# A change to a kernel

A Trainium2 kernel in raw Bass. Each change is traced through the code before it is run; then its result is given, and at the end why.

## The inputs

From the reference program:

~~~python
kernel_name = 'mk_seq_preln_d1_jaxref_r4_335a24'
~~~

The reference program's inputs, by name, type and shape:

~~~text
L0_attn_x: float32 [8, 1024, 256]
L0_attn_ln_g: float32 [256]
L0_attn_ln_b: float32 [256]
L0_attn_W_in: float32 [1024, 256]
L0_attn_conv_w: float32 [512, 4]
L0_attn_conv_b: float32 [512]
L0_attn_W_xp: float32 [48, 512]
L0_attn_W_dt: float32 [512, 16]
L0_attn_b_dt: float32 [512]
L0_attn_A_log: float32 [512, 16]
L0_attn_D: float32 [512]
L0_attn_W_out: float32 [256, 512]
L0_ffn_router_w: float32 [256, 8]
L0_ffn_router_b: float32 [8]
L0_ffn_we_gate: float32 [8, 256, 256]
L0_ffn_we_up: float32 [8, 256, 256]
L0_ffn_we_down: float32 [8, 256, 256]
~~~

## The kernel

This version passes the check below. Parts that the changes do not touch are left out, as marked.

~~~python
from contextlib import ExitStack
import numpy as np
import concourse.bass as bass
from concourse import mybir
F32 = mybir.dt.float32
U32 = mybir.dt.uint32
ALU = mybir.AluOpType
ACT = mybir.ActivationFunctionType
AX_X = mybir.AxisListType.X
P = 128
BATCH, SEQ, DM = 8, 1024, 256
DI, NS, TAPS, RANK = 512, 16, 4, 16
NE = 8
T = 512
NQ = BATCH * SEQ // T
QT = T // P
DC = DM // P
CC = DI // P
R = 4
G = NS // R
J = P // 32
UN = CC * G
EPS = 1e-5
CAP = NQ * T + P
ZERO_PAGE = NE * CAP
ROWS = ZERO_PAGE + P
RW = DM + 2
NOWHERE = 4.0 * NQ * T
LAST = 3 * NE - 2
NTH = 16
# ... lines 31 to 37 stand in the diff
class Batch:
    def __init__(self, q, before):
        self.q, self.b = q, q % 3
        self.ready = UN * (q + 1)
        self.nk = LAST if q == NQ - 1 else 2 * QT if q > 0 else 1
        self.tiles = before.tiles + before.nk if before else 0
        rows = [(k, t) for k in range(2) for t in range(QT)]
        a_slot = 2 if q >= NQ - 2 else 2
        self.scatter = {row: self.ready + SCATTER + n // a_slot for n, row in enumerate(rows)}
        self.swap = self.scatter[0, QT - 1]
        if q == NQ - 1:
            first = max(self.ready + TAIL_AT, before.at[-1] + 1)
            self.at = [first + k for k in range(self.nk)]
        elif q == NQ - 2:
            self.at = [self.ready + k for k in [18, 19, 21, 23, 24, 25, 26, 30]]
        else:
            self.at = [self.ready + k for k in TILE_AT[2 * QT - self.nk:]]
ALL = []
for q in range(NQ):
    ALL.append(Batch(q, ALL[-1] if ALL else None))
TILES = 2 * QT * NQ + NE - 1
assert ALL[-1].tiles + ALL[-1].nk == TILES
NT, NK = QT * NQ, LAST
BEGINS = {}
for g in ALL:
    for k in range(g.nk):
        assert g.at[k] not in BEGINS and g.at[k] > max(BEGINS, default=-99)
        BEGINS[g.at[k]] = g, k
TOTAL_SLOTS = ALL[-1].at[-1] + 9
def scattered(s):
    return [(g.q, k, t) for g in ALL for (k, t), at in g.scatter.items() if at == s]
def tiles_in(s, late=None):
# ... lines 70 to 98 stand in the diff
    return listed(MAKES, MAKES0, s, place)
def taken_in(s, place):
    return listed(TAKES, TAKES0, s, place)
TURNED, DOWN = [], []
for s in range(FIRST, TOTAL_SLOTS):
    for _ in tiles_in(s - 3, False):
        DOWN.append((s, len(TURNED)))
    for _ in tiles_in(s, False):
        TURNED.append((s, len(DOWN)))
RESULTS_BEFORE = [sum(d[0] < s for d in DOWN) for s, _ in TURNED]
TOKENS_BEFORE = [n for _, n in DOWN]
TOKENS_WITH = [sum(t[0] <= s for t in TURNED) for s, _ in DOWN]
LATE = len(TURNED)
RING = [item for s in range(FIRST, TOTAL_SLOTS) for place in range(5) for item in made_in(s, place)]
MADE = {item: k + 1 for k, item in enumerate(RING)}
TAKEN = {item: k + 1 for k, item in enumerate(RING)}
FIVE = sum(q == 0 and name[0] in "XUWPZ" or name == "D0" and q == 0 for q, name in RING)
assert all(q == 0 for q, _ in RING[:FIVE])
BANK = {item: k % 5 if k < FIVE else 0 for k, item in enumerate(RING)}
BEFORE = {}
for k, item in enumerate(RING):
    BEFORE[item] = next((o for o in reversed(RING[max(0, k - 5):k]) if BANK[o] == BANK[item]), None)
MADE_ALL, TAKEN_ALL = {}, {}
for q, name in RING:
    MADE_ALL[q, name[0]] = MADE[q, name]
    TAKEN_ALL[q, name[0]] = TAKEN[q, name]
def mamba_moe(nc, x, w_in, w_xp, w_dt, w_out, w_moe, chan, a_log, ln_gb, r_w, r_b, consts, out):
    with ExitStack() as ctx:
        def sb(name, shape, dt=F32):
            return ctx.enter_context(nc.sbuf_tensor(name, shape, dt))
        def ps(name, shape):
# ... lines 130 to 133 left out
        def lies(at, *shape):
            n, names = int(np.prod(shape)), "abcd"[:len(shape)]
            flat = arena[:, at:at + n]
# ... lines 137 to 140 left out
        d_conv = lies(2048, CC, TAPS, P)
        xnT = lies(4096, DC, T)
        ubuf = lies(5120, 2, T + TAPS - 1)
        dtb = lies(6150, 2, T)
        dtub = lies(7174, 2, T)
# ... lines 146 to 152 left out
        w_xp_s = sb("w_xp_s", [P, CC, RANK + 2 * NS])
        w_out_s = sb("w_out_s", [P, CC, DM])
        chan_s = sb("chan_s", [P, CC, TAPS + 3])
        a_s = sb("a_s", [P, UN, J])
        ln_s = sb("ln_s", [P, 2, DC])
        rw_s = sb("rw_s", [P, DC, NE])
        rb_s = sb("rb_s", [P, NE])
        const_s = sb("const_s", [P, 2 * P + 32 + 2 * NE + NT + NK])
        ident = const_s[:, 0:P]
        sumsel = const_s[:, P:P + 32]
        before = const_s[:, P + 32:2 * P + 32]
        ones = const_s[:, 2 * P + 32 + NE:2 * P + 33 + NE].to_broadcast([P, P])
        iota = const_s[:, 2 * P + 32:2 * P + 32 + NE]
        ones_e = const_s[:, 2 * P + 32 + NE:2 * P + 33 + NE]
        AT = 2 * P + 32 + 2 * NE
        rows_k = const_s[:, AT:AT + NT]
        iota_k = const_s[:, AT + NT:AT + NT + NK]
        lane = sb("lane", [P, 2])
        token = sb("token", [P, NT])
        nhalf = sb("nhalf", [P, QT])
        eps = sb("eps", [P, QT])
        one = sb("one", [P, QT])
        share = sb("share", [P, QT])
        mshare = sb("mshare", [P, QT])
        zero3 = sb("zero3", [P, TAPS - 1])
        d_skip = sb("d_skip", [P, CC, P])
        w_e = sb("w_e", [P, 2, DC * 2 * DM + 2 * DM])
        xs = sb("xs", [P, 3, QT, DM])
        xn_t = sb("xn_t", [P, QT * DM])
        xn = xn_t[:, :].rearrange("p (i d) -> p i d", d=DM)
        xfT = xn_t[:, :].rearrange("p (c t) -> p c t", t=T)
        total = sb("total", [P, 2, QT])
        square = sb("square", [P, 2, QT])
        rst = sb("rst", [P, 2, QT, 13])
# ... lines 187 to 193 stand in the diff
        xf = sb("xf", [P, 2, QT, RW])
        lg = sb("lg", [P, QT, NE])
        mx = sb("mx", [P, QT, 8])
        ix = sb("ix", [P, QT, 8], U32)
        gap = sb("gap", [P, QT, 2])
        wv = sb("wv", [P, 2, QT])
        hot = sb("hot", [P, 2, QT, NE])
        r5 = sb("r5", [P, QT + 2, NE])
        row2 = sb("row2", [P, 2, QT, NE])
        posf = sb("posf", [P, 2, QT])
        pos = sb("pos", [P, 2, 2, QT], U32)
        count_e = sb("count_e", [P, NE + 1])
        upto = sb("upto", [P, NE + 1])
        some = sb("some", [P, NE + 1])
        taken = sb("taken", [P, NE])
# ... lines 209 to 216 stand in the diff
        tb = sb("tb", [P, 3, LAST], U32)
        te_pad = sb("te_pad", [P, NE], U32)
        xt = sb("xt", [P, NX, RW])
        xT = sb("xT", [P, 2, DC, P])
        yt = sb("yt", [P, NY, DM])
        th = sb("th", [P, 2, DC, P])
        hT = sb("hT", [P, 2, DC, P])
        hT2 = b_bc[:, 0:2, 0:DM].rearrange("p b (c t) -> p b c t", t=P)
        nothing = sz[:, 0, 0, 0:RW]
        dA = ps("dA", [P, J, T])
        yps = ps("yps", [P, T])
        ring = ps("ring", [P, T])
        p_a = ps("p_a", [P, 2 * DM])
        p_g = ps("p_g", [P, 4, P])
        bc_d = nc.dram_tensor("bc_d", (2 * NS, T), F32, kind="Internal").ap()
        dt_d = nc.dram_tensor("dt_d", (2, 2, CC, P, T), F32, kind="Internal").ap()
        sorted_x = nc.dram_tensor("sorted_x", (ROWS, RW), F32, kind="Internal").ap()
        s_w = sem("s_w")
        s_w2 = sem("s_w2")
        s_init = sem("s_init")
        s_diag = sem("s_diag")
        s_a = sem("s_a")
        s_x = [sem(f"s_x{i}") for i in range(3)]
        s_tot = sem("s_tot")
        s_mean = [sem(f"s_mean{k}") for k in range(2)]
        s_sq = [sem(f"s_sq{k}") for k in range(2)]
        s_pow = [sem(f"s_pow{k}") for k in range(2)]
        s_rs = [sem(f"s_rs{k}") for k in range(2)]
        s_xs = sem("s_xs")
        s_xn = sem("s_xn")
        s_ring = sem("s_ring")
        s_ract = sem("s_ract")
# ... lines 249 to 252 left out
        s_dt = sem("s_dt")
        s_e = sem("s_e")
        s_s = sem("s_s")
        s_one = sem("s_one")
        s_l = sem("s_l")
        s_t = sem("s_t")
        s_sp = sem("s_sp")
        s_sub = sem("s_sub")
# ... lines 261 to 290 left out
        s_xt = [sem(f"s_xt{i}") for i in range(NX)]
# ... lines 292 to 315 left out
        def wait(eng, s, value):
            if value > 0:
                eng.wait_ge(s, value)
# ... lines 319 to 333 left out
        def _(sp):
# ... lines 335 to 337 left out
                             (chan_s[:], chan), (w_in_s[:], w_in)):
                sp.dma_start(dst, src).then_inc(s_w, 16)
            for dst, src in ((w_xp_s, w_xp), (w_dt_s, w_dt), (a_s, a_log), (w_out_s, w_out), (rw_s, r_w), (rb_s, r_b)):
                sp.dma_start(dst[:], src).then_inc(s_w2, 16)
            sp.dma_start(xs[:, 1], x_v[1]).then_inc(s_x[1], 16)
            def load_x(q):
                wait(sp, s_x2w, 16 * (q - 2))
                wait(sp, s_xf, q - 2)
                sp.dma_start(xs[:, q % 3], x_v[q]).then_inc(s_x[q % 3], 16)
            def store_bc(q):
                wait(sp, s_ract, TAKEN[q, "P0"])
                for g in range(G):
                    wait(sp, s_b[g], 64 * q)
                    wait(sp, s_c[g], 64 * q)
                sp.dma_start(bc_d, xd[RANK:RANK + 2 * NS, :]).then_inc(s_bcw, 16)
            def load_b(q, g):
                wait(sp, s_bcw, 16 * q + 16)
                wait(sp, s_dbu, UN * q - G + g + 1)
                for r in range(R):
                    src = bc_d[R * g + r:R * g + r + 1, :].to_broadcast([32, T])
                    sp.dma_start(b_bc[32 * r:32 * r + 32, g, :], src).then_inc(s_b[g], 16)
            def load_c(q, g):
                used = UN * q - G + g + 1
                wait(sp, s_bcw, 16 * q + 16)
                wait(sp, s_m2, used)
                wait(sp, s_hp, used)
                if q % 2 == 1:
                    sp.wait_ge(s_last, UN * (q // 2) + UN - G + g + 1)
                for r in range(R):
                    src = bc_d[NS + R * g + r:NS + R * g + r + 1, :].to_broadcast([32, T])
                    sp.dma_start(c_bc[32 * r:32 * r + 32, g, :], src).then_inc(s_c[g], 16)
# ... lines 369 to 375 stand in the diff
                used = G * (CC * q + c - 1)
                sp.wait_ge(s_dtw[c % 2], 32 * (2 * q + c // 2 + 1))
                wait(sp, s_exp, J * used)
                wait(sp, s_dbu, used)
                for k, (dst, s) in enumerate(((rep_dt, s_rdt), (rep_dtu, s_rdtu))):
                    src = dt_d[q % 2, k, c].rearrange("(j d) t -> d j t", j=J)
                    for r in part:
                        sp.dma_start(dst[32 * r:32 * r + 32, c % 2], src).then_inc(s[c % 2], 16)
            def store_x2(q):
                wait(sp, s_ract, TAKEN_ALL[q, "O"])
                sp.dma_start(out_v[q], xs[:, q % 3]).then_inc(s_x2w, 16)
            def tile_row(eng, g, k):
                return eng.value_load(tb[0:1, g.b, k:k + 1], min_val=0, max_val=ZERO_PAGE)
            def load_tile(g, k):
                v = g.tiles + k
                if k == 0:
                    scattered_all(sp, 0, g.q)
                    scattered_all(sp, 1, g.q)
                    sp.wait_ge(s_te, g.q + 1)
                    if g.q == NQ - 1:
                        sp.wait_ge(s_zero, 16 * (NE + 1))
                wait(sp, s_add, 16 * (v - NX + 1))
                at = tile_row(sp, g, k)
                sp.dma_start(xt[:, v % NX, :], sorted_x[bass.ds(at, P), :]).then_inc(s_xt[v % NX], 16)
            chosen = {}
            def load_expert(g, k):
                v = g.tiles + k
                sp.wait_ge(s_te, g.q + 1)
                e = chosen[v] = sp.value_load(te[0:1, g.b, k:k + 1], min_val=0, max_val=NE - 1)
                wait(sp, s_tg, v - 1)
                sp.dma_start(w_e[:, v % 2, 0:DC * 2 * DM],
                             w_moe[bass.ds(e, 1), :, 0:DC * 2 * DM].rearrange("a p n -> p (a n)")).then_inc(s_wgu[v % 2], 16)
            def load_down(g, k):
                v = g.tiles + k
                e = chosen.pop(v)
                wait(sp, s_td, v - 1)
                sp.dma_start(w_e[:, v % 2, DC * 2 * DM:DC * 3 * DM],
                             w_moe[bass.ds(e, 1), :, DC * 2 * DM:DC * 3 * DM].rearrange("a p n -> p (a n)")).then_inc(s_wdn[v % 2], 16)
            def no_tokens(e):
                sp.wait_ge(s_none, 2)
                if e < NE:
                    sp.wait_ge(s_pad, 1)
                    at = sp.value_load(te_pad[0:1, e:e + 1], min_val=0, max_val=ZERO_PAGE - T - P)
                    dst, n = sorted_x[bass.ds(at, T + P), :].rearrange("(k p) d -> p k d", p=P), (T + P) // P
                else:
                    dst, n = sorted_x[ZERO_PAGE:ROWS, :].rearrange("(k p) d -> p k d", p=P), 1
                sp.dma_start(dst, nothing.unsqueeze(1).to_broadcast([P, n, RW])).then_inc(s_zero, 16)
            def load_late(e):
                if e < 4:
                    sp.wait_ge(s_ring, max(MADE_ALL[NQ - 1, kind] for kind in "ZW"))
                elif e < 6:
                    sp.wait_ge(s_ring, MADE_ALL[NQ - 1, "D"])
                    sp.wait_ge(s_bcw, 16 * NQ)
                    for i in range(2):
                        sp.wait_ge(s_dtw[i], 64 * NQ)
                else:
                    sp.wait_ge(s_exp, J * (UN * NQ - G))
                    sp.wait_ge(s_dbu, UN * NQ - G)
                sp.dma_start(arena[:, 6 * DM * e:6 * DM * (e + 1)], w_moe[e]).then_inc(s_wall, 16)
            sp.wait_ge(s_init, 11)
            sp.wait_ge(s_w2, 96)
# ... lines 437 to 443 stand in the diff
                if n == 4 and 0 <= q - 1 < NQ:
                    store_x2(q - 1)
                if n == 4 and 2 <= q + 2 < NQ:
                    load_x(q + 2)
                for g, k in tiles_in(s - 1, False):
                    load_down(g, k)
                for g, k in tiles_in(s + 1):
                    load_tile(g, k)
                if q >= 0 and front and n >= 12:
                    load_b(q + 1, n - 12)
                if s == -12:
                    for g in range(G):
                        load_b(0, g)
                if q == NQ - 1 and n in (4, 5, 6, 7, 9, 10, 13, 14):
                    load_late((4, 5, 6, 7, 9, 10, 13, 14).index(n))
                if 0 <= q < NQ and n in (0, 4, 8):
                    load_rep(q, n // G + 1, (0, 1))
                if q >= 0 and front and n == 12 or s == -9:
                    load_rep(q + 1, 0, (0, 1))
                if 0 <= q < NQ and n - 1 in (0, 4, 8):
                    load_rep(q, (n - 1) // G + 1, (2, 3))
                if q >= 0 and front and n - 1 == 12 or s == -9:
                    load_rep(q + 1, 0, (2, 3))
                if n == 0 and 0 <= q < NQ:
                    load_c(q, G - 1)
                if front and n >= 13:
                    load_c(q + 1, n - 13)
                for g, k in tiles_in(s + 1, False):
                    load_expert(g, k)
                if q == NQ - 1:
                    for e, at in enumerate((11, 11, 12, 12, 13, 13, 14, 14, 15)):
                        if n == at:
# ... lines 476 to 479 left out
        def _(pe):
# ... lines 481 to 487 left out
            def in_proj(q, ch):
                name = f"U{ch}" if ch < CC else f"Z{ch - CC}"
                pe.wait_ge(s_ract, TAKEN_ALL[q, "X"])
# ... lines 491 to 493 left out
            def conv(q, c):
                if q == 0:
                    pe.wait_ge(s_diag, (TAPS + 1) * (c + 1))
                pe.wait_ge(s_ract, TAKEN[q, f"U{c}"])
# ... lines 498 to 500 left out
            def x_proj(q):
# ... lines 502 to 504 left out
                for c in range(CC):
                    last = pe.matmul(bank(q, "P0")[0:RANK + 2 * NS, :], w_xp_s[:, c, :], uc[:, q % 2, c, :], start=c == 0, stop=c == CC - 1)
                last.then_inc(s_ring, 1)
            def dt_proj(q, c):
                pe.wait_ge(s_ract, TAKEN[q, "P0"])
                pe.matmul(bank(q, f"D{c}"), w_dt_s[:, c * P:(c + 1) * P], xd[:], start=True, stop=True).then_inc(s_ring, 1)
            def out_proj(q, a):
                pe.wait_ge(s_yg, CC * (q + 1))
                pe.wait_ge(s_xs, q + 1)
                for i in range(2 * a, 2 * a + 2):
                    for c in range(CC):
# ... lines 516 to 524 left out
            def router(q):
                pe.wait_ge(s_ract, TAKEN_ALL[q, "F"])
# ... lines 527 to 548 left out
            def make(item):
                last = BEFORE[item]
                if last:
                    pe.wait_ge(s_ract, TAKEN[last])
# ... lines 553 to 557 left out
                if kind == "Z":
                    in_proj(q, CC + c)
# ... lines 560 to 563 left out
                if kind == "D":
# ... lines 565 to 573 left out
            def weigh(u):
# ... lines 575 to 578 left out
                if g == 0:
                    wait(pe, s_yg, CC * q + c)
                    pe.matmul(yps[:], d_skip[:, c, :], uc[:, q % 2, c, :], start=True, stop=False, skip_group_check=True)
# ... lines 582 to 597 left out
            def tile_transpose(g, k):
                v = g.tiles + k
                pe.wait_ge(s_xt[v % NX], 16 * (v // NX + 1))
                wait(pe, s_xv, v)
                wait(pe, s_yv, RESULTS_BEFORE[v])
                for c in range(DC):
                    last = pe.transpose(p_a[:, c * P:(c + 1) * P], xt[:, v % NX, c * P:(c + 1) * P], ident)
# ... lines 605 to 615 left out
            def late_transpose(g, k):
                v = g.tiles + k
                pe.wait_ge(s_xt[v % NX], 16 * (v // NX + 1))
# ... lines 619 to 622 left out
                for c in range(DC):
                    last = pe.transpose(dA[:, 2 + v % 2, c * P:(c + 1) * P], xt[:, v % NX, c * P:(c + 1) * P], ident)
                last.then_inc(s_ta, 1)
            expert = {}
            def late_gate_up(g, k):
# ... lines 628 to 631 left out
                if v == LATE:
                    pe.wait_ge(s_yg, CC * NQ)
# ... lines 634 to 683 left out
        def _(act):
            act.wait_ge(s_w, 80)
            act.wait_ge(s_init, 11)
            def decay_rates():
                act.wait_ge(s_w2, 96)
                act.activation(a_s[:], a_s[:], ACT.Exp).then_inc(s_a, 1)
                act.wait_ge(s_a, 1)
                act.activation(a_s[:], a_s[:], ACT.Copy, scale=-1.0).then_inc(s_a, 1)
                act.wait_ge(s_a, 2)
            def diagonals(c):
                for k in range(TAPS):
                    act.activation(d_conv[:, c, k, :], ident, ACT.Copy, scale=chan_s[:, c, k:k + 1]).then_inc(s_diag, 1)
                act.activation(d_skip[:, c, :], ident, ACT.Copy, scale=chan_s[:, c, TAPS + 2:TAPS + 3]).then_inc(s_diag, 1)
# ... lines 697 to 712 left out
            def squares(k, q):
# ... lines 714 to 717 left out
                for i in range(QT):
                    last = act.activation(unread[:, i, 0:DM], xs[:, q % 3, i, :], ACT.Square, bias=rst[:, k, i, 11:12], accum_out=square[:, k, i:i + 1])
                last.then_inc(s_sq[k], 1)
            def norm_x(q):
                act.wait_ge(s_rs[0], q + 1)
                for i in range(QT):
                    last = act.activation(xn[:, i, :], xs[:, q % 3, i, :], ACT.Identity, scale=rst[:, 0, i, 5:6], bias=rst[:, 0, i, 7:8])
                last.then_inc(s_xn, 1)
                act.wait_ge(s_xn, q + 1)
                for i in range(QT):
                    last = act.activation(xs[:, q % 3, i, :], xs[:, q % 3, i, :], ACT.Identity, scale=rst[:, 0, i, 8:9], bias=rst[:, 0, i, 9:10])
                last.then_inc(s_xs, 1)
            def norm_x2(q):
                act.wait_ge(s_rs[1], q + 1)
                for i in range(QT):
                    last = act.activation(xf[:, q % 2, i, 0:DM], xs[:, q % 3, i, :], ACT.Identity, scale=rst[:, 1, i, 1:2], bias=rst[:, 1, i, 3:4])
                last.then_inc(s_xf, 1)
                act.wait_ge(s_tables, 5)
                act.activation(xf[:, q % 2, :, DM + 1].bitcast(U32), token[:, QT * q:QT * q + QT], ACT.Copy).then_inc(s_token, 1)
            def take_u(q, c):
                v = CC * q + c
                if v >= 2:
                    act.wait_ge(s_ring, MADE[(v - 2) // CC, f"W{(v - 2) % CC}"])
                head = zero3[:] if q % 2 == 0 else halo[:, c, :]
                act.activation(ubuf[:, c % 2, 0:TAPS - 1], head, ACT.Copy).then_inc(s_halo, 1)
                act.wait_ge(s_halo, v + 1)
                if q % 2 == 0:
                    act.activation(halo[:, c, :], bank(q, f"U{c}")[:, T - TAPS + 1:T], ACT.Copy)
                act.activation(ubuf[:, c % 2, TAPS - 1:], bank(q, f"U{c}"), ACT.Copy).then_inc(s_ract, 1)
            def take_conv(q, c):
                wait(act, s_yg, CC * (q - 2) + c + 1)
                act.activation(uc[:, q % 2, c, :], bank(q, f"W{c}"), ACT.Identity, bias=chan_s[:, c, TAPS:TAPS + 1]).then_inc(s_ract, 1)
            def take_z(q, c):
                if q >= 2:
                    act.wait_ge(s_ring, MADE_ALL[q - 2, "O"])
                act.activation(sz[:, q % 2, c, :], bank(q, f"Z{c}"), ACT.Copy).then_inc(s_ract, 1)
            def take_xd(q):
                wait(act, s_bcw, 16 * q)
                n = RANK + 2 * NS
                act.activation(xd[0:n, :], bank(q, "P0")[0:n, :], ACT.Copy).then_inc(s_ract, 1)
            def take_dt(q, c):
                wait(act, s_dtw[c % 2], 32 * (2 * q + c // 2))
# ... lines 760 to 776 stand in the diff
            def silu_z(q):
                act.wait_ge(s_ract, TAKEN_ALL[q, "Z"])
                act.activation(sz[:, q % 2], sz[:, q % 2], ACT.Silu).then_inc(s_sz, 1)
            def take(item):
                q, name = item
                if name == "SU":
                    return silu_u(q)
                if name == "SZ":
                    return silu_z(q)
                if name[0] == "E":
                    return exp_abs(q, int(name[1]))
                if name[0] == "L":
                    return log_one(q, int(name[1]))
                act.wait_ge(s_ring, MADE[item])
                kind, c = name[0], int(name[1])
                if kind == "X":
                    if q >= 1:
                        act.wait_ge(s_ring, MADE_ALL[q - 1, "Z"])
                    act.activation(xnT[:, c, :], bank(*item), ACT.Identity,
                                   scale=ln_s[:, 0, c:c + 1], bias=ln_s[:, 1, c:c + 1]).then_inc(s_ract, 1)
                if kind == "U":
                    take_u(q, c)
                if kind == "W":
                    take_conv(q, c)
                if kind == "Z":
                    take_z(q, c)
                if kind == "P":
                    take_xd(q)
                if kind == "D":
                    take_dt(q, c)
                if kind == "O":
# ... lines 808 to 811 left out
                    last.then_inc(s_ract, 1)
                if kind == "F":
                    if q + 2 < NQ:
                        act.wait_ge(s_ring, MADE_ALL[q + 2, "X"])
                    act.activation(xfT[:, c, :], ring[:], ACT.Copy).then_inc(s_ract, 1)
                if kind == "R":
                    wait(act, s_lg, LG * q)
                    act.activation(lg[:], ring[:, 0:QT * NE].rearrange("p (i e) -> p i e", e=NE), ACT.Copy).then_inc(s_ract, 1)
                if kind == "K":
                    wait(act, s_state, q)
                    act.activation(r5[:], ring[:, 0:(QT + 2) * NE].rearrange("p (i e) -> p i e", e=NE), ACT.Copy).then_inc(s_ract, 1)
            def decay(u, j):
# ... lines 824 to 826 left out
                if u == 0:
                    act.wait_ge(s_ract, TAKEN[RING[FIVE - 1]])
# ... lines 829 to 831 left out
                act.activation(dA[:, j, :], rep_dt[:, c % 2, j, :], ACT.Exp, scale=a_s[:, n, j:j + 1]).then_inc(s_exp, 1)
# ... lines 833 to 838 left out
            def keep3(u):
# ... lines 840 to 845 left out
                act.activation(hs[:, u % 3, 3, T - 1:T], carry[:, n, 3:4], ACT.Copy, scale=c_bc[:, n % G, T - 1:T]).then_inc(s_last, 1)
            def gap_exp(q):
                act.wait_ge(s_gap, q + 1)
                act.activation(gap[:, :, 1], gap[:, :, 0], ACT.Exp).then_inc(s_ge, 1)
# ... lines 850 to 859 left out
            def take_y(g, k):
# ... lines 861 to 864 left out
                wait(act, s_add, 16 * (v - NY + 1))
                act.activation(yt[:, v % NY, :], p_a[:, DM:2 * DM], ACT.Copy, scale=xt[:, v % NX, DM:DM + 1]).then_inc(s_yv, 1)
# ... lines 867 to 871 left out
            def tanh(g, k):
# ... lines 873 to 875 left out
                act.activation(th[:, v % 2], gate(g, v), ACT.Tanh, scale=0.5).then_inc(s_tanh, 1)
# ... lines 877 to 934 left out
        def _(dve):
            def tables():
                dve.wait_ge(s_w, 80)
                dve.tensor_reduce(lane[:, 0:1], before, AX_X, ALU.add).then_inc(s_tables, 1)
                dve.tensor_scalar(r5[:, QT, :], iota, float(CAP), None, ALU.mult).then_inc(s_tables, 1)
                dve.tensor_scalar(r5[:, QT + 1, :], iota, 0.0, None, ALU.mult).then_inc(s_tables, 1)
                dve.wait_ge(s_tables, 1)
                dve.tensor_scalar(lane[:, 1:2], lane[:, 0:1], -1.0, float(P - 1), ALU.mult, ALU.add).then_inc(s_tables, 1)
                dve.wait_ge(s_tables, 4)
                dve.tensor_scalar(token[:], rows_k, lane[:, 1:2], None, ALU.add).then_inc(s_tables, 1)
                dve.tensor_scalar(past[:, :, NE + 1], rows_k[:, 0:LAST], 1.0, None, ALU.mult).then_inc(s_tables, 1)
            def scan(u, j):
                q, n = u // UN, u % UN
                first = q % 2 == 0
                init = 0.0 if first else carry[:, n, j:j + 1]
# ... lines 950 to 952 left out
                if not first:
                    dve.wait_ge((s_carry01, s_carry01, s_carry2, s_carry3)[j], UN * (q // 2) + n + 1)
                return dve.tensor_tensor_scan(out_ap, dA[:, j, :], hs[:, u % 3, j, :], init, ALU.mult, ALU.add)
            def unit_first(u):
# ... lines 957 to 962 left out
                dve.tensor_tensor(hs[:, u % 3, 0:2], dA[:, 0:2], c_bc[:, g, :].unsqueeze(1).to_broadcast([P, 2, T]),
                                  ALU.mult).then_inc(s_m01, 1)
# ... lines 965 to 968 left out
            def unit_last(u):
# ... lines 970 to 972 left out
                dve.tensor_tensor(hs[:, u % 3, 2], dA[:, 2], c_bc[:, g, :], ALU.mult).then_inc(s_m2, 1)
            def gated(q, c):
                dve.wait_ge(s_ymm, UN * q + G * (c + 1))
                dve.wait_ge(s_sz, q + 1)
                dve.tensor_tensor(sz[:, q % 2, c, :], yps[:], sz[:, q % 2, c, :], ALU.mult).then_inc(s_yg, 1)
            def route(q):
# ... lines 979 to 984 left out
                dve.wait_ge(s_ract, TAKEN[q, "R0"])
# ... lines 986 to 994 left out
            def weights(q):
# ... lines 996 to 1003 left out
                then(dve.tensor_scalar(wv[:, 0], e, 1.0, 2.0, ALU.add, ALU.mult))
                then(dve.reciprocal(w0, wv[:, 0]))
                then(dve.tensor_tensor(wv[:, 1], w0, e, ALU.mult))
            def place(q):
# ... lines 1008 to 1014 left out
                dve.wait_ge(s_ract, TAKEN[q, "K0"])
                dve.wait_ge(s_init, 11)
                dve.wait_ge(s_tables, 6)
                a = step_of(dve.tensor_tensor(row2[:], hot[:], r5[:, 0:QT, :].unsqueeze(1).to_broadcast([P, 2, QT, NE]), ALU.mult))
                b = step_of(dve.tensor_tensor(full[:, :, 1:NTH], r5[:, QT + 1, :].unsqueeze(2).to_broadcast([P, NE, NTH - 1]),
                                              rows_k[:, 0 if last else 1:NTH - 1 if last else NTH].unsqueeze(1).to_broadcast([P, NE, NTH - 1]),
# ... lines 1021 to 1024 left out
                a2 = step_of(dve.tensor_reduce(posf[:], row2[:], AX_X, ALU.add))
                dve.wait_ge(s_place, b)
                c = step_of(dve.tensor_reduce(count_e[:, 1:NE + 1], full[:, :, 1:NTH], AX_X, ALU.add))
# ... lines 1028 to 1031 left out
                e = step_of(dve.tensor_tensor_scan(upto[:], ones_e.to_broadcast([P, NE + 1]), count_e[:], 0.0, ALU.mult, ALU.add))
                dve.wait_ge(s_place, e)
                f = step_of(dve.tensor_tensor(past[:, 0:nk, 0:NE + 1], upto[:].unsqueeze(1).to_broadcast([P, nk, NE + 1]),
                                              iota_k[:, 0:nk].unsqueeze(2).to_broadcast([P, nk, NE + 1]), ALU.is_le))
                g5 = step_of(dve.scalar_tensor_tensor(base[:, 1:NE + 1], upto[:, 0:NE], -float(P), head[:], ALU.mult, ALU.add))
# ... lines 1037 to 1040 left out
                dve.tensor_reduce(tef[:, 0:nk], past[:, 0:nk, 1:NE], AX_X, ALU.add).then_inc(s_past, 1)
# ... lines 1042 to 1045 left out
                k = step_of(dve.tensor_tensor(past[:, 0:nk], past[:, 0:nk], step[:].unsqueeze(1).to_broadcast([P, nk, NE + 2]), ALU.mult))
                dve.wait_ge(s_place, j)
                dve.scalar_tensor_tensor(r5[:, QT + 1, :], taken[:], -float(P), r5[:, QT + 1, :], ALU.mult, ALU.add).then_inc(s_state, 1)
                dve.tensor_copy(te[:, g.b, 0:nk], tef[:, 0:nk])
                dve.wait_ge(s_place, k)
                m = step_of(dve.tensor_reduce(tbf[:, 0:nk], past[:, 0:nk], AX_X, ALU.add))
# ... lines 1052 to 1054 left out
            def activate(g, k):
                v = g.tiles + k
                dve.wait_ge(s_tanh, v + 1)
                dve.scalar_tensor_tensor(th[:, v % 2], th[:, v % 2], 1.0, gate(g, v), ALU.add, ALU.mult).then_inc(s_ga, 1)
# ... lines 1059 to 1063 left out
                dve.tensor_tensor(hT[:, v % 2], th[:, v % 2], up(g, v), ALU.mult).then_inc(s_h, 1)
            for s in range(FIRST, TOTAL_SLOTS):
# ... lines 1066 to 1084 left out
                if tail and n == 0:
                    gated(q - 1, CC - 1)
# ... lines 1087 to 1091 left out
        def _(pool):
# ... lines 1093 to 1104 left out
            def deviation(k, q):
# ... lines 1106 to 1114 left out
                then(col(12), square[:, k], share[:], ALU.mult)
                then(col(0), col(12), eps[:], ALU.add)
                then(col(1), col(0), nhalf[:], ALU.pow)
                if k == 1:
                    pool.tensor_tensor(col(3), col(11), col(1), ALU.mult).then_inc(s_rs[k], 1)
                    return
                then(col(9), col(11), col(1), ALU.mult)
                then(col(8), col(1), one[:], ALU.add)
                then(col(4), col(1), col(1), ALU.mult)
                then(col(6), col(4), col(12), ALU.mult)
                then(col(10), col(6), eps[:], ALU.add)
                then(col(3), col(10), nhalf[:], ALU.pow)
                pool.tensor_tensor(col(5), col(1), col(3), ALU.mult)
                pool.tensor_tensor(col(7), col(9), col(3), ALU.mult).then_inc(s_rs[k], 1)
            def mean(k, q):
                if k == 0:
                    pool.wait_ge(s_tot, q + 1)
                else:
                    pool.wait_ge(s_ract, TAKEN_ALL[q, "O"])
                wait(pool, s_xs if k == 0 else s_xf, q)
                pool.tensor_tensor(rst[:, k, :, 11], total[:, k], mshare[:], ALU.mult).then_inc(s_mean[k], 1)
            def drive(u):
                q, n = u // UN, u % UN
                c, g = n // G, n % G
                pool.wait_ge(s_rdtu[c % 2], 64 * (2 * q + c // 2 + 1))
                pool.wait_ge(s_b[g], 64 * (q + 1))
                wait(pool, s_ymm, u - 2)
                pool.tensor_tensor(hs[:, u % 3], rep_dtu[:, c % 2], b_bc[:, g, :].unsqueeze(1).to_broadcast([P, J, T]), ALU.mult).then_inc(s_dbu, 1)
            def weigh(u):
                q, n = u // UN, u % UN
                g = n % G
                pool.wait_ge(s_h3, u + 1)
# ... lines 1147 to 1168 stand in the diff
                pool.wait_ge(s_token, q + 1)
                if k == 1:
                    pool.wait_ge(s_swap, q + 1)
                if q == NQ - 1:
                    pool.wait_ge(s_zero, 16 * (NE + 1))
                pool.indirect_dma_start(out=sorted_x, out_offset=bass.IndirectOffsetOnAxis(ap=pos[:, q % 2, k, t:t + 1], axis=0),
                                        in_=xf[:, q % 2, t, :], in_offset=None).then_inc(s_sct[k][q % 2], 16)
            def add_rows(g, k):
                v = g.tiles + k
                pool.wait_ge(s_yv, v + 1)
                pool.wait_ge(s_x2w, 16 * (g.q + 1))
                wait(pool, s_add, 16 * v)
                number = xt[:, v % NX, DM + 1:DM + 2].bitcast(U32)
                pool.indirect_dma_start(out=out_rows, out_offset=bass.IndirectOffsetOnAxis(ap=number, axis=0), in_=yt[:, v % NY, :], in_offset=None,
                                        bounds_check=NQ * T - 1, oob_is_err=False, compute_op=ALU.add).then_inc(s_add, 16)
            def no_token():
                pool.wait_ge(s_ring, MADE_ALL[NQ - 2, "O"])
                pool.memset(nothing, 0.0).then_inc(s_none, 1)
                pool.wait_ge(s_none, 1)
                pool.memset(nothing[:, DM + 1:DM + 2].bitcast(U32), int(NOWHERE)).then_inc(s_none, 1)
            for s in range(FIRST, TOTAL_SLOTS):
                q, n = s // UN, s % UN
                if 0 <= s + 1 < UN * NQ:
                    drive(s + 1)
                for p in ahead(s, 9, -19):
                    mean(0, p)
                for g, k in tiles_in(s - 4, False):
                    add_rows(g, k)
                for g, k in tiles_in(s - 5, True):
                    add_rows(g, k)
                for p, k, t in scattered(s):
                    scatter(p, k, t)
                for p in ahead(s, 10, -16):
                    deviation(0, p)
                if 0 <= s < UN * NQ:
                    weigh(s)
                if n == 3 and 0 <= q - 1 < NQ:
# ... lines 1206 to 1220 stand in the diff
def kernel(**inputs):
    import concourse.bacc as bacc
    from concourse.bass_utils import run_bass_kernel_spmd
    i = {k[3:]: np.asarray(v) for k, v in inputs.items()}
    def rows(a, k):
        return a.reshape(k, P, -1).transpose(1, 0, 2)
    def cols(a, k):
        return a.reshape(k, P).T
    w_dt = np.zeros((P, DI), np.float32)
    w_dt[:RANK] = i["attn_W_dt"].T
    chan = np.concatenate([rows(i["attn_conv_w"], CC)] + [cols(i[n], CC)[:, :, None] for n in
                          ("attn_conv_b", "attn_b_dt", "attn_D")], axis=2)
    a_log = i["attn_A_log"].reshape(CC, J, 32, G, R).transpose(4, 2, 0, 3, 1).reshape(P, UN, J)
    moe = np.concatenate(
        [np.concatenate([i["ffn_we_gate"], i["ffn_we_up"]], axis=2).reshape(NE, DC, P, 2 * DM).transpose(0, 2, 1, 3).reshape(NE, P, -1),
         i["ffn_we_down"].reshape(NE, DC, P, DM).transpose(0, 2, 1, 3).reshape(NE, P, -1)], axis=2)
    lane = np.arange(P)
    consts = np.concatenate([np.eye(P), lane[:, None] % 32 == np.arange(32)[None, :],
                             lane[:, None] < lane[None, :], np.ones((P, P)), np.tile(np.arange(NE), (P, 1)),
                             np.ones((P, NE)), np.tile(P * np.arange(NT), (P, 1)), np.tile(np.arange(NK), (P, 1))],
                            axis=1).astype(np.float32)
    arrays = {
        "x": i["attn_x"],
        "w_in": rows(i["attn_W_in"].T, DC),
        "w_xp": rows(i["attn_W_xp"].T, CC),
        "w_dt": w_dt,
        "w_out": rows(i["attn_W_out"].T, CC),
        "w_moe": moe,
        "chan": chan,
        "a_log": a_log,
# ... lines 1251 to 1265 left out
~~~

## The check

Each version is built for the chip and then run in the instruction-level simulator with its race detector on. The run must end, and the outputs must be finite and agree with the reference within bounds. A version can fail by a data race, a semaphore race, a deadlock, NaN or inf, wrong values, a read of memory that it has not written, or a refusal by the build. The simulator fills memory that was never written with NaN and refuses most reads of bytes that still belong to an earlier tile. The race detector takes semaphore waits and drains, with what follows from them, as order. Queue order serves between TensorE's matmuls and transposes, except in the row-tile case below; on another engine it does not order a compute instruction's write after an earlier compute instruction's read, whatever the distance. It also counts as data races, when nothing orders them, two engines on one PSUM bank and 32-partition quadrant, reads included; two matmuls from different row tiles of one tiling mode into one bank and quadrant; and two Pool instructions in which different Q7 cores both read or both write the same 16 partitions, the cores being counted from each operand's start partition. A wait on an engine's compute instruction covers its earlier compute instructions. Most reads of SBUF or PSUM bytes last written under another tensor's name are refused, padding included.

## Change 1, to the kernel above

~~~diff
--- before.py
+++ after.py
@@ -31,7 +31,7 @@
 FIRST = -UN - 7
 SCATTER = 8
 LG, PL, WT = 2, 13, 3
-NX, NY = 7, 2
+NX, NY = 6, 2
 LATE_FROM = UN * NQ + 1
 TILE_AT = [17, 20, 22, 24, 26, 28, 29, 31]
 TAIL_AT = 9
@@ -70,29 +70,40 @@
     return [BEGINS[s]] if s in BEGINS and late in (None, s >= LATE_FROM) else []
 MAKES = {(-21, 2): ["X0"], (-20, 1): ["X1"], (-20, 3): ["U0"], (-19, 4): ["U1"], (-17, 1): ["W0"], (-17, 2): ["W1"],
          (-14, 0): ["U2"], (-14, 1): ["U3"], (-12, 0): ["W2"], (-12, 4): ["W3"], (-11, 2): ["P0"], (-10, 3):
-         ["D0"], (-9, 1): ["Z0"], (-8, 1): ["Z2"], (-8, 3): ["Z1"], (-7, 0): ["Z3"], (-6, 0): ["D1"], (-2, 0):
-         ["D2"], (0, 4): ["D3"], (16, 2): ["O0"], (17, 3): ["O1"], (20, 1): ["F0"], (20, 4): ["F1"], (21, 0):
+         ["D0"], (-9, 0): ["D1"], (-9, 2): ["Z0"], (-8, 1): ["Z2"], (-8, 3): ["Z1"], (-7, 0): ["Z3"], (-2, 0):
+         ["D2"], (-1, 0): ["D3"], (16, 2): ["O0"], (17, 3): ["O1"], (20, 1): ["F0"], (20, 4): ["F1"], (21, 0):
          ["R0"], (24, 0): ["K0"]}
 TAKES = {(-20, 0): ["X0"], (-20, 2): ["X1"], (-19, 2): ["U0"], (-18, 0): ["U1"], (-17, 1): ["W0"], (-16, 1): ["W1"],
          (-14, 4): ["U2"], (-13, 1): ["U3"], (-12, 0): ["W2"], (-11, 1): ["W3"], (-11, 2): ["SU"], (-10, 1):
-         ["P0"], (-9, 0): ["D0", "E0"], (-9, 3): ["Z0"], (-8, 0): ["L0"], (-8, 1): ["Z2"], (-7, 0): ["Z1"], (-7,
-         4): ["Z3"], (-6, 0): ["SZ"], (-6, 1): ["D1"], (-5, 1): ["E1"], (-3, 0): ["L1"], (-1, 0): ["D2", "E2"],
-         (0, 1): ["L2"], (1, 3): ["D3", "E3"], (2, 2): ["L3"], (17, 2): ["O0"], (18, 1): ["O1"], (20, 2):
+         ["P0"], (-9, 0): ["D0"], (-9, 2): ["D1", "E0"], (-9, 4): ["Z0"], (-8, 0): ["L0"], (-8, 1): ["Z2"], (-7, 0): ["Z1"], (-7,
+         4): ["Z3"], (-6, 0): ["SZ"], (-1, 0): ["D2"], (-1, 1): ["D3", "E2"],
+         (0, 1): ["L2"], (17, 2): ["O0"], (18, 1): ["O1"], (20, 2):
          ["F0"], (20, 3): ["F1"], (21, 3): ["R0"], (24, 0): ["K0"]}
 MAKES0 = {(-20, 1): ["X0", "X1"], (-19, 1): ["U0", "U1"], (-18, 1): ["W0", "U2"], (-17, 1): ["W1", "U3"], (-16, 1):
          ["W2"], (-15, 1): ["W3"], (-14, 1): ["P0"], (-13, 1): ["D0"], (-12, 1): ["Z0", "Z1"], (-11, 1): ["Z2",
-         "Z3"], (-4, 1): ["D1"], (-1, 2): ["D2"], (0, 4): ["D3"], (16, 2): ["O0"], (17, 3): ["O1"], (20, 1):
+         "Z3"], (-4, 1): ["D1"], (-1, 2): ["D2", "D3"], (16, 2): ["O0"], (17, 3): ["O1"], (20, 1):
          ["F0"], (20, 4): ["F1"], (21, 0): ["R0"], (24, 0): ["K0"]}
 TAKES0 = {(-20, 2): ["X0"], (-20, 3): ["X1"], (-19, 2): ["U0"], (-19, 3): ["U1"], (-18, 2): ["W0"], (-18, 3): ["U2"],
          (-17, 2): ["W1"], (-17, 3): ["U3"], (-16, 2): ["W2"], (-15, 2): ["W3"], (-15, 3): ["SU"], (-14, 2):
          ["P0"], (-13, 2): ["D0"], (-13, 3): ["E0"], (-12, 2): ["L0"], (-11, 0): ["Z0"], (-11, 1): ["Z1"], (-10,
          0): ["Z2"], (-10, 1): ["Z3"], (-9, 1): ["SZ"], (-4, 2): ["D1"], (-4, 3): ["E1"], (-2, 3): ["L1"], (-1,
-         3): ["D2"], (-1, 4): ["E2"], (0, 4): ["L2"], (1, 3): ["D3", "E3"], (2, 2): ["L3"], (17, 2): ["O0"],
+         2): ["D2"], (-1, 4): ["D3", "E2"], (0, 2): ["L2"], (17, 2): ["O0"],
          (18, 1): ["O1"], (20, 2): ["F0"], (20, 3): ["F1"], (21, 3): ["R0"], (24, 0): ["K0"]}
 def listed(table, first, s, place):
     return [(q, k) for q in range(NQ) for k in (table if q > 0 else first).get((s - UN * q, place), [])]
 def pieces(s, at, first):
     return [(q, c) for q in range(NQ) for c in range(CC) if s == UN * q + (at if q > 0 else first)[c]]
+def groups(q):
+    return ((0, 1), (1, 1), (2, 2)) if q == 0 else ((0, 2), (2, 2))
+def group_at(s, at, first):
+    return [(q, k) for q in range(NQ) for k in range(len(groups(q))) if s == UN * q + (at if q > 0 else first)[k]]
+def group_of(q, c):
+    return next(k for k, (first, n) in enumerate(groups(q)) if first <= c < first + n)
+def done_groups(q, k):
+    return sum(len(groups(p)) for p in range(q)) + k + 1
+def columns(q, k):
+    c, n = groups(q)[k]
+    return slice(c % 2, c % 2 + n)
 def ahead(s, n, second):
     return [q for q in range(NQ) if s == (second if q == 1 else UN * (q - 2) + n)]
 def made_in(s, place):
@@ -187,7 +198,7 @@
         halo = sb("halo", [P, CC, TAPS - 1])
         uc = sb("uc", [P, 2, CC, T])
         sz = sb("sz", [P, 2, CC, T])
-        t_s = sb("t_s", [P, T])
+        t_s = sb("t_s", [P, 2, T])
         b_bc = sb("b_bc", [P, G, T])
         c_bc = sb("c_bc", [P, G, T])
         carry = sb("carry", [P, UN, J])
@@ -209,8 +220,9 @@
         head = sb("head", [P, NE])
         base = sb("base", [P, NE + 2])
         step = sb("step", [P, NE + 2])
-        past = sb("past", [P, LAST, NE + 2])
-        full = sb("full", [P, NE, NTH])
+        past_t = sb("past", [P, NE + 2, LAST])
+        past = past_t[:, :, :].rearrange("p e k -> p k e")
+        full = past_t[:, 0:NE - 2].rearrange("p e k -> p (e k)")[:, 0:NE * NTH].rearrange("p (e h) -> p e h", h=NTH)
         tef = sb("tef", [P, LAST])
         tbf = sb("tbf", [P, LAST])
         te = sb("te", [P, 3, LAST], U32)
@@ -369,7 +381,7 @@
             def store_dt(q, c):
                 wait(sp, s_rdt[c % 2], 64 * (2 * (q - 2) + c // 2 + 1))
                 wait(sp, s_rdtu[c % 2], 64 * (2 * (q - 2) + c // 2 + 1))
-                sp.wait_ge(s_dt, CC * q + c + 1)
+                sp.wait_ge(s_dt, done_groups(q, group_of(q, c)))
                 for k, src in enumerate((dtb, dtub)):
                     sp.dma_start(dt_d[q % 2, k, c], src[:, c % 2, :]).then_inc(s_dtw[c % 2], 16)
             def load_rep(q, c, part):
@@ -437,7 +449,7 @@
             for s in range(FIRST, TOTAL_SLOTS):
                 q, n = s // UN, s % UN
                 front = 0 <= q + 1 < NQ
-                for p, k in pieces(s, (-4, -1, 1, 6), (-10, -1, 3, 6)):
+                for p, k in pieces(s, (-5, -5, 3, 3), (-10, -1, 3, 3)):
                     store_dt(p, k)
                 if q >= 0 and front and n == 7 or s == -13:
                     store_bc(q + 1)
@@ -760,17 +772,20 @@
                 act.activation(dtub[:, c % 2, :], bank(q, f"D{c}"), ACT.Abs, bias=chan_s[:, c, TAPS + 1:TAPS + 2])
                 act.activation(dtb[:, c % 2, :], bank(q, f"D{c}"), ACT.Relu, bias=chan_s[:, c, TAPS + 1:TAPS + 2]).then_inc(s_ract, 1)
             def exp_abs(q, c):
-                v = CC * q + c
-                act.wait_ge(s_ract, TAKEN[q, f"D{c}"])
-                act.activation(dtub[:, c % 2, :], dtub[:, c % 2, :], ACT.Exp, scale=-1.0).then_inc(s_e, 1)
-                act.wait_ge(s_e, v + 1)
-                wait(act, s_sub, v)
-                act.activation(t_s[:], dtub[:, c % 2, :], ACT.Identity, bias=1.0).then_inc(s_one, 1)
-                act.wait_ge(s_one, v + 1)
-                act.activation(t_s[:], t_s[:], ACT.Identity, bias=1.0, scale=-1.0).then_inc(s_s, 1)
+                k = group_of(q, c)
+                of, v = columns(q, k), done_groups(q, k)
+                act.wait_ge(s_ract, TAKEN[q, f"D{sum(groups(q)[k]) - 1}"])
+                act.activation(dtub[:, of, :], dtub[:, of, :], ACT.Exp, scale=-1.0).then_inc(s_e, 1)
+                act.wait_ge(s_e, v)
+                wait(act, s_sub, v - 1)
+                act.activation(t_s[:, of], dtub[:, of, :], ACT.Identity, bias=1.0).then_inc(s_one, 1)
+                act.wait_ge(s_one, v)
+                act.activation(t_s[:, of], t_s[:, of], ACT.Identity, bias=1.0, scale=-1.0).then_inc(s_s, 1)
             def log_one(q, c):
-                act.wait_ge(s_t, CC * q + c + 1)
-                act.activation(dtub[:, c % 2, :], dtub[:, c % 2, :], ACT.Ln, bias=1.0).then_inc(s_l, 1)
+                k = group_of(q, c)
+                of = columns(q, k)
+                act.wait_ge(s_t, done_groups(q, k))
+                act.activation(dtub[:, of, :], dtub[:, of, :], ACT.Ln, bias=1.0).then_inc(s_l, 1)
             def silu_u(q):
                 act.wait_ge(s_ract, TAKEN_ALL[q, "W"])
                 act.activation(uc[:, q % 2], uc[:, q % 2], ACT.Silu).then_inc(s_uc, 1)
@@ -1147,22 +1162,24 @@
                 pool.wait_ge(s_c[g], 64 * (q + 1))
                 end = T - 1 if q % 2 == 0 else T
                 pool.tensor_tensor(hs[:, u % 3, 3, 0:end], hs[:, u % 3, 3, 0:end], c_bc[:, g, 0:end], ALU.mult).then_inc(s_hp, 1)
-            def round_off(q, c):
-                pool.wait_ge(s_s, CC * q + c + 1)
-                pool.tensor_tensor(t_s[:], t_s[:], dtub[:, c % 2, :], ALU.add).then_inc(s_t, 1)
-            def less_lost(q, c):
-                v = CC * q + c
-                pool.wait_ge(s_l, v + 1)
-                pool.wait_ge(s_t, v + 1)
-                pool.tensor_tensor(dtub[:, c % 2, :], dtub[:, c % 2, :], t_s[:], ALU.add).then_inc(s_sub, 1)
-            def plus_relu(q, c):
-                v = CC * q + c
-                pool.wait_ge(s_sub, v + 1)
-                pool.tensor_tensor(dtb[:, c % 2, :], dtb[:, c % 2, :], dtub[:, c % 2, :], ALU.add).then_inc(s_sp, 1)
-            def dtu(q, c):
-                pool.wait_ge(s_sp, CC * q + c + 1)
+            def round_off(q, k):
+                of = columns(q, k)
+                pool.wait_ge(s_s, done_groups(q, k))
+                pool.tensor_tensor(t_s[:, of], t_s[:, of], dtub[:, of, :], ALU.add).then_inc(s_t, 1)
+            def less_lost(q, k):
+                of = columns(q, k)
+                pool.wait_ge(s_l, done_groups(q, k))
+                pool.wait_ge(s_t, done_groups(q, k))
+                pool.tensor_tensor(dtub[:, of, :], dtub[:, of, :], t_s[:, of], ALU.add).then_inc(s_sub, 1)
+            def plus_relu(q, k):
+                of = columns(q, k)
+                pool.wait_ge(s_sub, done_groups(q, k))
+                pool.tensor_tensor(dtb[:, of, :], dtb[:, of, :], dtub[:, of, :], ALU.add).then_inc(s_sp, 1)
+            def dtu(q, k):
+                of, (c, n) = columns(q, k), groups(q)[k]
+                pool.wait_ge(s_sp, done_groups(q, k))
                 pool.wait_ge(s_uc, q + 1)
-                pool.tensor_tensor(dtub[:, c % 2, :], dtb[:, c % 2, :], uc[:, q % 2, c, :], ALU.mult).then_inc(s_dt, 1)
+                pool.tensor_tensor(dtub[:, of, :], dtb[:, of, :], uc[:, q % 2, c:c + n, :], ALU.mult).then_inc(s_dt, 1)
             def scatter(q, k, t):
                 pool.wait_ge(s_pos, q + 1)
                 pool.wait_ge(s_w12, WT * (q + 1))
@@ -1206,15 +1223,15 @@
                     deviation(1, q - 1)
                 if s == UN * (NQ - 1) + 8:
                     no_token()
-                for p, k in pieces(s, (-8, -3, 0, 2), (-11, -1, 1, 2)):
+                for p, k in group_at(s, (-8, 0), (-11, -1, 1)):
                     less_lost(p, k)
                 if n == 2 and 0 <= q - 1 < NQ:
                     mean(1, q - 1)
-                for p, k in pieces(s, (-7, -2, 0, 4), (-11, -1, 1, 4)):
+                for p, k in group_at(s, (-7, 1), (-11, -1, 1)):
                     plus_relu(p, k)
-                for p, k in pieces(s, (-9, -4, -1, 1), (-12, -3, 0, 1)):
+                for p, k in group_at(s, (-9, -1), (-12, -3, 0)):
                     round_off(p, k)
-                for p, k in pieces(s, (-6, -2, 0, 4), (-11, -1, 1, 4)):
+                for p, k in group_at(s, (-6, 2), (-11, -1, 2)):
                     dtu(p, k)
 def program(nc, args):
     mamba_moe(nc, *args)
~~~

### Trace

1. Hunks in order.
- `NX` 7→6: `xt`, the `s_xt` list, load waits.
- `MAKES`/`TAKES` tables: D, E, L and Z0 items, their ring bank and `s_ring`/`s_ract` counts. New helpers `groups`, `group_at`, `group_of`, `done_groups`, `columns`.
- `t_s` becomes `[P, 2, T]`.
- `past` is stored as `[P, 10, 22]` and viewed transposed; `full` aliases its first 128 words.
- `store_dt` waits by group, and its slots move.
- `exp_abs` and `log_one` act on one or two columns; `s_e`, `s_one`, `s_s`, `s_l` count groups.
- Pool `round_off`, `less_lost`, `plus_relu`, `dtu` do the same with `s_t`, `s_sub`, `s_sp`, `s_dt`, and get new slots.

2. NX=6. The load of tile v waits `s_add >= 16*(v-5)`, so adds 0..v-6 have landed, and each add is the last reader of its `xt` slot. Can this stop SP? Regular batch: k=7 begins at 31 and loads in slot 30; k=1 began at 20 and is added at 24. Batch 14 begins tiles at 258, 259, 261, 263, 264, 265, 266, 270. Batch 15 starts at max(265, 271)=271. Its k=0 loads at 270 and needs the tile begun at 261, added at 266. Its k=6 loads at 276 and needs k=0, added by Pool in slot 276; that add waits for work on already loaded tiles and for `s_x2w`, whose stores SP has issued by then. No cycle is visible.

3. Space. `t_s` adds 2048 bytes, `full` gives back 512, `xt` gives back 1032: net +504 bytes per partition. The arena, `hs` and `rep_*` allocations are in left-out lines, so the total cannot be formed.

4. `full`. `past_t[:, 0:6]` is 132 contiguous words, of which 128 become `(8,16)`. Is persistent column 9 of `past` hit? It occupies words 198..219, so no. Step c reads `full`, then f writes `past` after `wait_ge(s_place, e)`. e comes after c on DVE, and a wait covers earlier instructions, so write-after-read is ordered. The next batch's b writes where m and the `tef` reduce read. m has a step number; its wait would sit in left-out lines 1052-1054, before `tb` can be produced from `tbf`. Shape and partition dimension stay legal: partitions remain dim 0. f writes columns 0..8 for 0:nk, tables writes column 9, so k reads only written words.

5. Group arithmetic. q=0: done counts 1, 2, 3; q=1: 4, 5; q=15: 32, 33. Each group increments each semaphore once. `sum(groups(q)[k]) - 1` gives D0, D1, D3 for q=0 and D1, D3 later, so exp waits for the last D of its group. Columns are 0:1, 1:2, 0:2 for q=0 and 0:2 later. `dtu` shapes are `[P, n, T]` on all three operands, with uc `c:c+n`. All are SBUF, legal on Pool.

6. Orders on the buffers. exp → wait `s_e` → t_s after `wait(act, s_sub, v-1)`, which frees t_s from the previous group → `s_one` → `s_s` → round_off → `s_t` → Ln → `s_l` → less_lost → `s_sub` → plus_relu → `s_sp` → dtu → `s_dt` → store. Each link has its wait. take_dt(q,c) overwrites dtb/dtub only after `32*(2q+c//2)`: for D2 of q≥1 that is c=0's store in SP slot -5, before take (-1,0); D3 likewise. D0 of q+1 in slot 7 needs stores made in slot 3.

7. Do takes keep the ring order? Steady makes modulo 16: O0(0,2), O1(1,3), U2, U3, W2(4,0), F0(4,1), F1 and W3(4,4), R0, P0(5,2), D0(6,3), D1(7,0), Z0(7,2), K0(8,0), Z2, Z1, Z3(9,0), X0, X1, U0, U1(13,4), D2(14,0), D3(15,0), W0(15,1), W1(15,2). Takes: O0(1,2) ... P0(6,1), D0(7,0), D1(7,2), Z0(7,4), K0(8,0), Z2, Z1(9,0), Z3, X0 ... U1(14,0), D2(15,0), D3(15,1), W0(15,1), W1(0,1). D3 and W0 share a place; `listed` goes by q, so D3 is first. The orders are equal. Near the start: D1 of q=0 before X1 of q=1 at (-4,1), takes the same; in slot -1: W0(q=1), D2, D3, W1(q=1), takes (-1,1), (-1,2), (-1,4), (0,1). FIVE is 16 and all those items belong to q=0.

8. D3 of q=0 at ACT (-1,4) waits `s_dtw[1] >= 32`: SP's store of c=1 in slot -1, needing `s_dt >= 2`, from dtu(0,1) in Pool slot -1. Pool there runs drive(0), less_lost, plus_relu, dtu; L1 came at (-2,3) and drive(0) needs loads of slots -12 and -9. PE stalls at W1 until (-1,4), but nothing in this chain needs PE. It is tight, but acyclic.

9. Consumers of the stores. load_rep c=2 at n=4 follows the store at 3; dtu at Pool slot 2 precedes it. load_rep c=0 at n=12 (offset -4) follows the store at -5. q=0: c=1 stored at -1, loaded at n=0. Pool in slot 2 issues drive(3), not drive(4), so it needs no later rep load.

10. L2 of q=0 moves from (0,4) to (0,2). It waits `s_t >= 3`, from round_off(0,2) in Pool slot 0, which stands after weigh(0), and weigh(0) waits `s_h3 >= 1`, which needs decay(0,3). Is decay(0,3) issued by ACT before place 2 of slot 0? The ACT loop (877-934) is left out. If unit 0's decays run in slot 0 with j=3 after place 2, this is a deadlock; if they run one slot ahead, as Pool's drive does, it is clear. The printed lines do not decide it. For q≥1, round_off stands in slot -1 and L2 at (0,1), so only the first batch is exposed.

11. Weighing. Counts, shapes, aliasing and ring order close. The riskiest new access is the pair of columns written in dtub by exp, closed by `wait_ge(s_ract, TAKEN[...])`, along with `full` over `past`, closed by the wait on e. The one open risk is a cycle at L2 of batch 0, resting on unseen lines. The forecast is a pass, with deadlock as the chief alternative.

Verdict before the run: it passes the check (chance of passing: 66 in 100).

### Result

The version passed the check. It also gave the right result on a Trainium2 chip.

## Why change 1 passed

A near version deadlocked:

~~~text
DeadlockException: Deadlock detected!
simulate(): machine quiescent with 6 timeline(s) still parked — deadlock:
  Core 0: ACT waits for PE, PE waits for ACT.
  Core 0: ACT is stuck at I-15077 (Activation, kernel.py:761): s_ring (Sem119) is 22 and must be >= 23. PE I-6977 (Matmult, kernel.py:511) would add 1, but comes 4 instructions after I-6973, where PE is stuck; 377 more instructions would add to it.
  Core 0: PE is stuck at I-6973 (EventSemaphore, just before kernel.py:511): s_ract (Sem120) is 21 and must be >= 22. ACT I-15077 (Activation, kernel.py:761) would add 1, but ACT is stuck at it; 378 more instructions would add to it.
[cut]
~~~

From that version to this one:

~~~diff
--- before.py
+++ after.py
@@ -77,10 +77,10 @@
          (-14, 4): ["U2"], (-13, 1): ["U3"], (-12, 0): ["W2"], (-11, 1): ["W3"], (-11, 2): ["SU"], (-10, 1):
          ["P0"], (-9, 0): ["D0"], (-9, 2): ["D1", "E0"], (-9, 4): ["Z0"], (-8, 0): ["L0"], (-8, 1): ["Z2"], (-7, 0): ["Z1"], (-7,
-         4): ["Z3"], (-6, 0): ["SZ"], (-1, 0): ["D2"], (-1, 2): ["D3", "E2"],
+         4): ["Z3"], (-6, 0): ["SZ"], (-1, 0): ["D2"], (-1, 1): ["D3", "E2"],
          (0, 1): ["L2"], (17, 2): ["O0"], (18, 1): ["O1"], (20, 2):
          ["F0"], (20, 3): ["F1"], (21, 3): ["R0"], (24, 0): ["K0"]}
 MAKES0 = {(-20, 1): ["X0", "X1"], (-19, 1): ["U0", "U1"], (-18, 1): ["W0", "U2"], (-17, 1): ["W1", "U3"], (-16, 1):
          ["W2"], (-15, 1): ["W3"], (-14, 1): ["P0"], (-13, 1): ["D0"], (-12, 1): ["Z0", "Z1"], (-11, 1): ["Z2",
-         "Z3"], (-4, 1): ["D1"], (-1, 1): ["D2"], (-1, 3): ["D3"], (16, 2): ["O0"], (17, 3): ["O1"], (20, 1):
+         "Z3"], (-4, 1): ["D1"], (-1, 2): ["D2", "D3"], (16, 2): ["O0"], (17, 3): ["O1"], (20, 1):
          ["F0"], (20, 4): ["F1"], (21, 0): ["R0"], (24, 0): ["K0"]}
 TAKES0 = {(-20, 2): ["X0"], (-20, 3): ["X1"], (-19, 2): ["U0"], (-19, 3): ["U1"], (-18, 2): ["W0"], (-18, 3): ["U2"],
~~~

The fragile place is slot -1, where batch 0's D2 and D3 meet batch 1's W0 and W1 on one ring bank. `BEFORE` makes each PE item wait for its predecessor's take, so both engines must follow one order. The code decides this.

Here `MAKES0` has `(-1, 2): ["D2", "D3"]`. The ring order is W0 = 22, D2 = 23, D3 = 24, W1 = 25, and the takes come at (-1,1), (-1,2), (-1,4), (0,1): the same order.

The near version made D2 at (-1,1), where `listed` puts batch 0 first: D2 = 22, W0 = 23. ACT still took W0 at (-1,1), before D2 at (-1,2). The message fits: ACT needs `s_ring` 23, which PE adds 4 instructions later (by position, likely the four conv taps of W0). PE needs `s_ract` 22, the take of D2, queued behind ACT's stuck instruction.

The near version also made W1 = 24 before D3 = 25 but took D3 first. Its steady `(-1, 2): ["D3", "E2"]` took D3 after the next batch's W0, although D3 was made first. Neither was reached. `(-1, 1)` restores that order, because the older batch is listed first. The chip run of this version was right; the near version on a chip was not run.

The trace in hindsight. The forecast was right. Step 7 decided it: it lists both orders modulo 16, notes that D3 and W0 share a place with "D3 is first", and sets out slot -1 of batch 0 against the takes. The recount agrees, at ring positions 22 to 25. Step 4 leaned on left-out lines for the reuse of `full` by the next batch, and step 10 on the unseen ACT loop for L2 of batch 0. The clean check settles that the L2 cycle does not occur and that no race was reported on `full`. Step 3 left the space total open, and the build settles it. Step 11 named dtub and `full` as the riskiest accesses, while the nearest failure was the ring order already closed in step 7.

To carry over. When make and take slots are moved in a schedule whose PE items each wait for the previous item's take on one bank, write out both orders, across neighbouring batches and for the special first batch too, with ties resolved as the listing code does.
